# A change to a kernel

A Trainium2 kernel in Tile for eight cores. Each change is traced through the code before it is run; then its result is given, and at the end why.

## The inputs

From the reference program:

~~~python
kernel_name = 'mk_macaron_d1_jaxref_r8_1ec511'
~~~

The reference program's inputs, by name, type and shape, before any split over the cores:

~~~text
L0_attn_x: bfloat16 [2, 512, 512]
L0_attn_norm_w: bfloat16 [512]
L0_attn_in_proj_w: bfloat16 [18560, 512]
L0_attn_conv_w: bfloat16 [10240, 4]
L0_attn_conv_b: bfloat16 [10240]
L0_attn_dt_bias: bfloat16 [128]
L0_attn_A_log: bfloat16 [128]
L0_attn_Dp: bfloat16 [128]
L0_attn_gnorm_w: bfloat16 [8192]
L0_attn_out_proj_w: bfloat16 [512, 8192]
L0_ffn_A: bfloat16 [8, 16, 512]
L0_ffn_B: bfloat16 [8, 512, 16]
L0_ffn_Wr: bfloat16 [8, 512]
L0_ffn_br: bfloat16 [8]
~~~

## The kernel

This version passes the check below.

~~~python
import ml_dtypes
import numpy as np
from concourse import bass, mybir
BF = mybir.dt.bfloat16
F16 = mybir.dt.float16
F32 = mybir.dt.float32
ACT = mybir.ActivationFunctionType
ALU = mybir.AluOpType
AX = mybir.AxisListType
GROUPS = [list(range(8))]
EPS = 1e-5
NEG = -30000.0
A_FLOOR = -75.0
NRAW = 6
NREP = 5
def input_shard_spec():
    m = ("core_a", "core_b", "hbm")
    return {
        "L0_attn_x": (None, m, None),
        "L0_attn_dt_bias": (m,),
        "L0_attn_A_log": (m,),
        "L0_attn_Dp": (m,),
        "L0_attn_gnorm_w": (m,),
        "L0_attn_out_proj_w": (None, m),
    }
def _tables():
    t = {}
    t["ident"] = np.eye(128).astype(ml_dtypes.bfloat16)
    t["idr"] = np.repeat(np.eye(32), 4, axis=0).astype(ml_dtypes.bfloat16)
    t["ident16"] = np.eye(128).astype(np.float16)
    k = np.arange(128)
    t["tri"] = (k[:, None] <= k[None, :]).astype(np.float32)
    t["mask"] = (k[None, :] >= k[:, None]).astype(ml_dtypes.bfloat16)
    mv = np.zeros((128, 16, 128), np.float16)
    for p in range(2):
        for h in range(16):
            mv[p * 16 + h, h, :] = 1
    half = np.arange(64)
    mv[64:, :, :] = np.where((k // 2)[None, :] < half[:, None], NEG, 0.0).astype(np.float16)[:, None, :]
    t["mv"] = mv.reshape(128, 2048)
    st = np.zeros((128, 128), np.float16)
    st[32:64] = 1
    st[64:] = ((k // 2)[None, :] == half[:, None]).astype(np.float16)
    t["st"] = st
    sel = np.zeros((128, 4, 64), np.float32)
    for e in range(4):
        sel[k, e, e * 16 + k % 16] = 1
    t["sel"] = sel.reshape(128, 256).astype(ml_dtypes.bfloat16)
    return t
def kernel(tc, ins, outs):
    nc = tc.nc
    x_in = ins["L0_attn_x"]
    w_in = ins["L0_attn_in_proj_w"]
    w_out = ins["L0_attn_out_proj_w"]
    out = outs[0]
    tabs = {n: nc.inline_tensor(v, name=f"tab_{n}") for n, v in _tables().items()}
    with (
        tc.sbuf_pool(name="const", bufs=1) as cp,
        tc.tile_pool(name="dram", bufs=1, space=bass.MemoryType.DRAM) as dp,
        tc.psum_pool(name="psum", bufs=2) as pp,
    ):
        def ps_mm():
            return pp.tile([128, 512], F32, tag="mm", name="mm")
        def ps_tp(dt=BF, shape=(128, 1024)):
            return pp.tile(list(shape), dt, tag="tp", name="tp")
        def ps_q():
            return pp.tile([128, 512], F32, tag="q", name="q", bufs=4)
        early = tc.sbuf_pool(name="early", bufs=1)
        ep = early.__enter__()
        x0 = cp.tile([128, 512], BF, name="x0")
        nc.sync.dma_start(out=x0[:], in_=x_in[:, :, :].rearrange("b t d -> (b t) d"))
        an = ep.tile([128, 512], BF, name="an")
        nc.sync.dma_start(out=an[:], in_=ins["L0_ffn_A"][:, :, :].rearrange("h r d -> (h r) d"))
        bnat = ep.tile([128, 4, 8, 16], BF, name="bnat")
        for q in range(4):
            nc.sync.dma_start(
                out=bnat[:, q],
                in_=ins["L0_ffn_B"][:, q * 128 : (q + 1) * 128, :].rearrange("h p r -> p h r"),
            )
        pid = nc.sync.partition_id()
        ident = cp.tile([128, 128], BF, name="ident")
        nc.scalar.dma_start(out=ident[:], in_=tabs["ident"][:, :])
        wrn = ep.tile([8, 512], BF, name="wrn")
        nc.scalar.dma_start(out=wrn[:], in_=ins["L0_ffn_Wr"][:, :])
        nc.scalar.preload_act_table_set("natural_log_exp_and_others")
        br_b = cp.tile([128, 8], BF, name="br_b")
        nc.gpsimd.dma_start(out=br_b[:], in_=ins["L0_ffn_br"][:].partition_broadcast(128))
        nwb = ep.tile([128, 512], BF, name="nwb")
        nc.gpsimd.dma_start(out=nwb[:], in_=ins["L0_attn_norm_w"][:].partition_broadcast(128))
        dtb = cp.tile([128, 16], F32, name="dtb")
        nc.gpsimd.dma_start(out=dtb[:], in_=ins["L0_attn_dt_bias"][:].partition_broadcast(128))
        alog = cp.tile([128, 16], F32, name="alog")
        nc.gpsimd.dma_start(out=alog[:], in_=ins["L0_attn_A_log"][:].partition_broadcast(128))
        wdn = ep.tile([16, 512], BF, name="wdn")
        nc.sync.dma_start(out=wdn[:], in_=w_in[bass.ds(pid * 16 + 18432, 16), :])
        wn = []
        wn78 = cp.tile([128, 4, 2, 512], BF, tag="big", name="wn78")
        def load_w(pr):
            t = wn78[:, pr - 7] if pr > 6 else ep.tile([128, 2, 512], BF, name=f"wn{pr}")
            wn.append(t)
            if pr == 0:
                nc.sync.dma_start(out=t[:, 0], in_=w_in[bass.ds(pid * 128 + 16384, 128), :])
                return nc.sync.dma_start(out=t[:, 1], in_=w_in[bass.ds(pid * 128 + 17408, 128), :])
            base = 8192 + (pr - 1) * 256 if pr < 5 else (pr - 5) * 256
            return nc.sync.dma_start(
                out=t if pr > 6 else t[:], in_=w_in[bass.ds(pid * 1024 + base, 256), :].rearrange("(j p) d -> p j d", p=128)
            )
        for pr in range(7):
            load_w(pr)
            if pr == 4:
                tri = cp.tile([128, 128], F32, name="tri")
                nc.sync.dma_start(out=tri[:], in_=tabs["tri"][:, :])
        eps = cp.tile([128, 1], F32, name="eps")
        nc.vector.memset(eps[:], EPS)
        eps2 = cp.tile([128, 1], F32, name="eps2")
        nc.vector.memset(eps2[:], EPS * EPS)
        one = cp.tile([128, 1], F32, name="one")
        nc.vector.memset(one[:], 1.0)
        onebf = cp.tile([128, 1], BF, name="onebf")
        nc.vector.memset(onebf[:], 1.0)
        ones = cp.tile([128, 128], F32, name="ones")
        nc.gpsimd.memset(ones[:], 1.0)
        onesb = cp.tile([128, 128], BF, name="onesb")
        nc.gpsimd.memset(onesb[:], 1.0)
        nident = cp.tile([128, 128], BF, name="nident")
        nc.gpsimd.tensor_scalar(out=nident[:], in0=ident[:], scalar1=-1.0, scalar2=None, op0=ALU.mult)
        zeros = cp.tile([128, 128], BF, name="zeros")
        nc.gpsimd.memset(zeros[:], 0.0)
        E = mybir.EngineType
        sched = tc.manual_schedule(engines={E.PE, E.Activation, E.DVE, E.SP})
        sched.__enter__()
        def small(shape, name, dt=F32):
            return cp.tile(shape, dt, tag=f"sm_{name}", name=name, bufs=1)
        awt = cp.tile([128, 4, 136], BF, name="awt")
        bf8 = cp.tile([128, 512], BF, name="bf8")
        def ffn_low(pl, rstd, p0, n, key=""):
            r = slice(p0, p0 + n)
            lg = small([128, 8], "lg" + key)
            nc.vector.scalar_tensor_tensor(
                out=lg[r], in0=pl[r, 128:136], scalar=rstd[r], in1=br_b[r], op0=ALU.mult, op1=ALU.add
            )
            nmx = small([128, 1], "nmx" + key)
            nc.vector.reduce_max(nmx[r], lg[r], axis=AX.X, negate=True)
            e = small([128, 8], "e" + key)
            se = small([128, 1], "se" + key)
            nc.scalar.activation(e[r], lg[r], ACT.Exp, bias=nmx[r], accum_out=se[r])
            rs = small([128, 1], "rs" + key)
            lowr = small([128, 128], "lowr" + key)
            nc.vector.tensor_scalar(out=lowr[r], in0=pl[r, 0:128], scalar1=rstd[r], scalar2=None, op0=ALU.mult)
            nc.vector.reciprocal(rs[r], se[r])
            low = small([128, 128], "low" + key, BF)
            nc.vector.scalar_tensor_tensor(
                out=low[r].rearrange("p (h r) -> p h r", h=8),
                in0=lowr[r].rearrange("p (h r) -> p h r", h=8),
                scalar=rs[r],
                in1=e[r].unsqueeze(2).to_broadcast([n, 8, 16]),
                op0=ALU.mult,
                op1=ALU.mult,
            )
            return low
        def ffn(xt, p0, n, result):
            r = slice(p0, p0 + n)
            mv2 = ln_stats([xt[r]], r)
            z = small([128, 512], "z", BF)
            nc.vector.tensor_scalar(out=z[r], in0=xt[r], scalar1=mv2[r, 0:1], scalar2=None, op0=ALU.subtract)
            rstd = rsqrt(mv2[r, 1:2], r, "rstd", bias=eps[r])
            yield
            tp = ps_tp()
            tv = tp[:, 0 : 4 * n].rearrange("p (k t) -> p k t", k=4)
            for k in range(4):
                nc.tensor.transpose(tv[:, k], z[r, k * 128 : (k + 1) * 128], ident[r, p0 : p0 + n])
            zt = small([128, 4, 128], "zt", BF)
            nc.vector.tensor_copy(zt[:, :, 0:n], tv)
            yield
            pl = ps_tp(F32, (128, 512))
            for k in range(4):
                nc.tensor.matmul(pl[r, 0:136], zt[:, k, 0:n], awt[:, k, :], start=k == 0, stop=k == 3)
            low = ffn_low(pl, rstd, p0, n)
            yield
            tp = ps_tp()
            nc.tensor.transpose(tp[:, 0:n], low[r], ident[r, p0 : p0 + n])
            lt = small([128, 128], "lt", BF)
            nc.vector.tensor_copy(lt[:, 0:n], tp[:, 0:n])
            yield
            po = ps_tp(F32, (128, 512))
            nc.tensor.matmul(po[r, :], lt[:, 0:n], bf8[:], start=True, stop=True)
            result.append(po)
        wT = cp.tile([128, 4, 2320], BF, tag="wT", name="wT")
        def w_dt():
            tp = pp.tile([128, 1024], BF, tag="q", name="wtp", bufs=4)
            for k in range(4):
                nc.tensor.transpose(tp[:, k * 16 : (k + 1) * 16], wdn[:, k * 128 : (k + 1) * 128], ident[0:16, 0:16])
            nc.scalar.copy(wT[:, :, 2304:2320], tp[:, 0:64].rearrange("p (k c) -> p k c", k=4))
        def w_pair(pr, act, later=False):
            tp = pp.tile([128, 1024], BF, tag="q", name="wtp", bufs=4)
            tv = tp[:].rearrange("p (k c) -> p k c", k=4)
            for jj in range(2):
                for k in range(4):
                    nc.tensor.transpose(
                        tv[:, k, jj * 128 : (jj + 1) * 128], wn[pr][:, jj, k * 128 : (k + 1) * 128], ident[:]
                    )
            def evac():
                (nc.scalar.copy if act else nc.vector.tensor_copy)(wT[:, :, pr * 256 : (pr + 1) * 256], tv)
            return evac if later else evac()
        woT = cp.tile([128, 8, 512], BF, name="woT")
        def w_out_pair(kk):
            tp = pp.tile([128, 1024], BF, tag="q", name="wtp", bufs=4)
            for a in range(2):
                for q in range(4):
                    nc.tensor.transpose(
                        tp[:, a * 512 + q * 128 : a * 512 + (q + 1) * 128],
                        won[:, q, (kk + a) * 128 : (kk + a + 1) * 128],
                        ident[:],
                    )
            for a in range(2):
                nc.scalar.activation(
                    woT[:, kk + a], tp[:, a * 512 : (a + 1) * 512], ACT.Copy, scale=gn[:, kk + a : kk + a + 1]
                )
        def ln_stats(parts, r, key=""):
            s6 = small([128, 2, 6], "s6" + key)[:, 0 : len(parts)]
            mv2 = small([128, 2], "mv2" + key)
            for i, part in enumerate(parts):
                nc.vector.bn_stats(s6[r, i], part)
            nc.vector.bn_aggr(mv2[r], s6[r])
            return mv2
        def rsqrt(src, r, name, **kw):
            ln = small([128, 1], "l" + name)
            rt = small([128, 1], name)
            nc.scalar.activation(ln[r], src, ACT.Ln, **kw)
            nc.scalar.activation(rt[r], ln[r], ACT.Exp, scale=-0.5)
            return rt
        full = slice(0, 128)
        mv2 = ln_stats([x0[:]], full)
        d = small([128, 512], "z", BF)
        nc.vector.tensor_scalar(out=d[:], in0=x0[:], scalar1=mv2[:, 0:1], scalar2=None, op0=ALU.subtract)
        tp = ps_tp()
        tpv = tp[:, 0:512].rearrange("p (k c) -> p k c", k=4)
        for k in range(4):
            nc.tensor.transpose(tpv[:, k], an[:, k * 128 : (k + 1) * 128], ident[:])
        nc.scalar.copy(awt[:, :, 0:128], tpv)
        rstd = rsqrt(mv2[:, 1:2], full, "rstd", bias=eps[:])
        tp = ps_tp()
        tv = tp[:, 0:512].rearrange("p (k t) -> p k t", k=4)
        for k in range(4):
            nc.tensor.transpose(tv[:, k], d[:, k * 128 : (k + 1) * 128], ident[:])
        zt = small([128, 4, 128], "zt", BF)
        nc.vector.tensor_copy(zt[:], tv)
        tp = pp.tile([128, 1024], BF, tag="mm", name="mm")
        tpv = tp[:, 0:32].rearrange("p (k c) -> p k c", k=4)
        for k in range(4):
            nc.tensor.transpose(tpv[:, k], wrn[:, k * 128 : (k + 1) * 128], ident[0:8, 0:8])
        nc.scalar.copy(awt[:, :, 128:136], tpv)
        pl = ps_tp(F32, (128, 512))
        for k in range(4):
            nc.tensor.matmul(pl[:, 0:136], zt[:, k], awt[:, k, :], start=k == 0, stop=k == 3)
        low = ffn_low(pl, rstd, 0, 128)
        tp = ps_tp()
        for q in range(4):
            nc.tensor.transpose(tp[:, q * 128 : (q + 1) * 128], bnat[:, q].rearrange("p h r -> p (h r)"), ident[:])
        nc.scalar.activation(bf8[:], tp[:, 0:512], ACT.Copy, scale=8.0)
        po = ps_mm()
        nc.tensor.matmul(po[:], ident[:], x0[:], start=True, stop=False)
        w_dt()
        tp = ps_tp()
        nc.tensor.transpose(tp[:, 0:128], low[:], ident[:])
        lt = small([128, 128], "lt", BF)
        nc.vector.tensor_copy(lt[:], tp[:, 0:128])
        nc.tensor.matmul(po[:], lt[:], bf8[:], start=False, stop=True)
        w0 = w_pair(0, True, later=True)
        mv2 = ln_stats([po[:]], full)
        h = ep.tile([128, 512], BF, name="h")
        s = rsqrt(mv2[:, 1:2], full, "s", scale=1.0 + EPS, bias=eps2[:])
        w0()
        diag = ep.tile([128, 128], BF, name="diag")
        for i in range(2):
            sl = slice(i * 256, (i + 1) * 256)
            nc.vector.scalar_tensor_tensor(
                out=h[:, sl], in0=po[:, sl], scalar=mv2[:, 0:1], in1=nwb[:, sl], op0=ALU.subtract, op1=ALU.mult
            )
            if i == 0:
                nc.vector.tensor_scalar(out=diag[:], in0=ident[:], scalar1=s[:], scalar2=None, op0=ALU.mult)
        w1 = w_pair(1, True, later=True)
        hmine = cp.tile([128, 2, 4, 64], BF, name="hmine")
        for i in range(2):
            tp = ps_tp(F32, (128, 512))
            for k in range(2):
                kk = 2 * i + k
                nc.tensor.matmul(
                    tp[:, k * 128 : (k + 1) * 128], h[:, kk * 128 : (kk + 1) * 128], diag[:], start=True, stop=True
                )
            trigger = (nc.scalar.copy if i else nc.vector.tensor_copy)(
                hmine[:, :, 2 * i : 2 * i + 2, :].rearrange("p b k t -> p k b t"),
                tp[:, 0:256].rearrange("p (k b t) -> p k b t", k=2, b=2),
            )
        w1()
        rstd = rsqrt(mv2[:, 1:2], full, "rstd", bias=eps[:])
        trigger = trigger.ins
        def after_gather(dma):
            tc.add_manual_dep(
                dma.ins,
                trigger.name,
                mybir.DependencyInfo(mybir.DependencyClass.Sync, mybir.DependencyReason.DATA),
                reason="the gather goes first on the DMA engines",
            )
        def gtab(shape, dt, name, src, rows=slice(0, 128), pool=None):
            t = (pool or cp).tile(shape, dt, name=name)
            after_gather(nc.sync.dma_start(out=t[rows], in_=src))
            return t
        sttab = gtab([128, 128], F16, "sttab", tabs["st"][:, :])
        mktab = gtab([128, 128], F16, "mktab", tabs["mv"][64:128, 0:128], slice(64, 128))
        mvboth = cp.tile([128, 2, 16, 128], F16, tag="mv", name="mvboth")
        mvs = [mvboth[:, i] for i in range(2)]
        for t in mvs:
            after_gather(nc.sync.dma_start(out=t[0:32], in_=tabs["mv"][0:32, :].rearrange("p (h i) -> p h i", h=16)))
        mvtab = gtab(
            [64, 16, 128], F16, "mvtab", tabs["mv"][0:32, :].rearrange("p (h i) -> p h i", h=16), slice(32, 64)
        )
        ident16 = gtab([128, 128], F16, "ident16", tabs["ident16"][:, :])
        st = cp.tile([128, 8, 128], F16, name="st")
        for pr in range(7, 9):
            after_gather(load_w(pr))
        hT = cp.tile([128, 2, 8, 4, 64], BF, tag="hT", name="hT")
        with tc.collective(replica_groups=GROUPS, shared_outs=[hT[:]], sems=8) as cc:
            for b in range(2):
                inc = cc.remote_dma_broadcast_einops(
                    hT[:, b], hmine[:, b], remote_sem=cc.sems[b], repeat="R p k t -> S p R k t"
                )
            for b in range(2):
                cc.wait_inc(cc.sems[b], inc, acquire=[hT[:, b]])
        rp = small([128, 1], "rp")
        nc.vector.tensor_scalar(out=rp[:], in0=rstd[:], scalar1=1.0, scalar2=None, op0=ALU.add)
        rm = small([128, 1], "rm")
        nc.vector.tensor_scalar(
            out=rm[:], in0=rstd[:], scalar1=mv2[:, 0:1], scalar2=-1.0, op0=ALU.mult, op1=ALU.mult
        )
        res = cp.tile([128, 512], F32, name="res")
        nc.vector.tensor_scalar(
            out=res[:], in0=po[:], scalar1=rp[:], scalar2=rm[:], op0=ALU.mult, op1=ALU.add
        )
        res_hi = cp.tile([128, 512], BF, name="res_hi")
        nc.gpsimd.tensor_copy(res_hi[64:128], res[64:128])
        res_lo = cp.tile([128, 512], BF, name="res_lo")
        nc.gpsimd.tensor_tensor(out=res_lo[64:128], in0=res[64:128], in1=res_hi[64:128], op=ALU.subtract)
        nega = cp.tile([128, 16], F32, name="nega")
        nc.scalar.activation(nega[:], alog[:], ACT.Exp)
        for pr in range(2, 5):
            w_pair(pr, pr % 2 == 0)
        raws = []
        for i in range(NRAW):
            t = cp.tile([128, 515], BF, name=f"raw{i}")
            nc.gpsimd.memset(t[:, 0:3], 0.0)
            raws.append(t)
        nc.gpsimd.tensor_copy(st[:], sttab[:].unsqueeze(1).to_broadcast([128, 8, 128]))
        for t in mvs:
            nc.gpsimd.tensor_copy(t[64:128], mktab[64:128].unsqueeze(1).to_broadcast([64, 16, 128]))
        def dt_chain():
            pd = ps_mm()
            for q in range(8):
                b, c = divmod(q, 4)
                for hh in range(2):
                    for k in range(4):
                        nc.tensor.matmul(
                            pd[hh * 64 : (hh + 1) * 64, q * 16 : (q + 1) * 16],
                            hT[:, b, 2 * c + hh, k, :],
                            wT[:, k, 2304:2320],
                            start=k == 0,
                            stop=k == 3,
                        )
            pdv = pd[:, 0:128].rearrange("p (q h) -> p q h", q=8)
            z = dtile("dz")
            nc.vector.tensor_tensor(out=z[:], in0=pdv, in1=dtb[:].unsqueeze(1).to_broadcast([128, 8, 16]), op=ALU.add)
            az = dtile("daz")
            nc.scalar.activation(az[:], z[:], ACT.Abs)
            nc.scalar.activation(az[:], az[:], ACT.Exp, scale=-1.0)
            nc.scalar.activation(az[:], az[:], ACT.Ln, bias=one[:])
            yield
            dtv = dtile("dtv")
            nc.vector.scalar_tensor_tensor(out=dtv[:], in0=z[:], scalar=0.0, in1=az[:], op0=ALU.max, op1=ALU.add)
            av = dtile("av")
            nc.vector.tensor_tensor(
                out=av[:], in0=dtv[:], in1=nega[:].unsqueeze(1).to_broadcast([128, 8, 16]), op=ALU.mult
            )
            nc.vector.tensor_scalar(out=av[:], in0=av[:], scalar1=-1.0, scalar2=A_FLOOR, op0=ALU.mult, op1=ALU.max)
            lndt = dtile("lndt")
            nc.vector.tensor_scalar(out=lndt[:], in0=dtv[:], scalar1=1e-18, scalar2=None, op0=ALU.max)
            nc.scalar.activation(lndt[:], lndt[:], ACT.Ln)
            yield
            pc = ps_tp(F32, (128, 512))
            avf = av[:].rearrange("p q h -> p (q h)")
            nc.tensor.matmul(pc[:, 0:128], tri[:], avf, start=True, stop=True)
            nc.tensor.matmul(pc[:, 128:256], ones[:], avf, start=True, stop=True)
            pcv = pc[:, 0:256].rearrange("p (s q h) -> p s q h", s=2, q=8)
            yield
            acs = dtile("acs")
            nc.vector.tensor_copy(acs[:], pcv[:, 0])
            jp = dtile("jp")
            nc.vector.tensor_tensor(out=jp[:], in0=lndt[:], in1=acs[:], op=ALU.subtract)
            pk = wp.tile([128, 8, 64], F16, name="pk")
            nc.vector.tensor_copy(pk[:, :, 0:16], jp[:])
            nc.vector.tensor_tensor(out=pk[:, :, 16:32], in0=jp[:], in1=pk[:, :, 0:16], op=ALU.subtract)
            nc.vector.tensor_copy(pk[:, :, 32:48], acs[:])
            nc.vector.tensor_tensor(out=pk[:, :, 48:64], in0=acs[:], in1=pk[:, :, 32:48], op=ALU.subtract)
            ei = dtile("ei", BF)
            nc.scalar.activation(ei[:], acs[:], ACT.Exp)
            nc.scalar.activation(dA[:], pcv[:, 1], ACT.Exp)
            nc.vector.tensor_tensor(out=dec[:], in0=jp[:], in1=pcv[:, 1], op=ALU.add)
            yield
            tpk = ps_tp(F16)
            for q in range(8):
                nc.tensor.transpose(tpk[0:64, q * 128 : (q + 1) * 128], pk[:, q, :], ident16[:])
            nc.scalar.copy(ipT[32:64], tpk[32:64, :].rearrange("p (q j) -> p q j", q=8))
            nc.vector.tensor_copy(st[0:32], tpk[0:32, :].rearrange("p (q j) -> p q j", q=8))
            nc.scalar.activation(dec[:], dec[:], ACT.Exp)
            tpe = ps_tp()
            for q in range(8):
                nc.tensor.transpose(tpe[0:16, q * 128 : (q + 1) * 128], ei[:, q, :], ident[:])
            eT = wp.tile([128, 16, 128], BF, tag="E", name="eT", bufs=3)[0:16, 0:8]
            yield
            nc.vector.tensor_copy(eT[:], tpe[0:16, :].rearrange("p (q j) -> p q j", q=8))
            nc.sync.dma_start(out=e_d[:, :, :].rearrange("q h i -> h q i"), in_=eT[:])
        def rhs_h(k, b):
            return hT[:, b, :, k, :]
        def in_proj(j, b, ps):
            for k in range(4):
                nc.tensor.matmul(
                    ps[:].rearrange("p (r t) -> p r t", r=8),
                    wT[:, k, j * 128 : (j + 1) * 128],
                    rhs_h(k, b),
                    start=k == 0,
                    stop=k == 3,
                )
            return ps
        raw_d = {}
        count = [0]
        def pre_conv(j, b, act=False):
            ps = in_proj(j, b, ps_mm())
            raw = raws[count[0] % NRAW]
            count[0] += 1
            (nc.scalar.copy if act else nc.vector.tensor_copy)(raw[:, 3:515], ps[:])
            d = dp.tile([32, 4, 515], BF, name=f"raw_d{j}_{b}")
            nc.sync.dma_start(out=d[:, :, :].rearrange("c g t -> g c t"), in_=raw[:])
            raw_d[j, b] = d
        reps = {}
        def load_rep(j, b):
            d = raw_d[j, b][:, :, :]
            t = wp.tile([128, 2060], BF, tag="rep", name="rep", bufs=NREP)
            nc.sync.dma_start(
                out=t[:, 0:2057], in_=bass.AP(d.tensor, d.offset, [[2060, 32], [1, 4], [1, 2057]])
            )
            reps[j, b] = t
        def conv(j, b, dst):
            ps = ps_mm()
            t = reps[j, b]
            for g in range(4):
                nc.tensor.matmul(
                    ps[g * 32 : (g + 1) * 32, :],
                    dg[:, j * 4 + g, :],
                    t[:, g * 515 : g * 515 + 512],
                    start=True,
                    stop=True,
                )
            nc.scalar.activation(dst, ps[:], ACT.Silu, bias=cb[:, j : j + 1])
        bcT = cp.tile([128, 2, 2, 512], BF, name="bcT")
        btok = cp.tile([128, 2, 3, 128], BF, name="btok")
        cbm = cp.tile([128, 2, 4, 128], BF, name="cbm")
        def bc_stage(b):
            tp = ps_tp()
            for c in range(3):
                nc.tensor.transpose(tp[:, c * 128 : (c + 1) * 128], bcT[:, b, 0, c * 128 : (c + 1) * 128], ident[:])
            nc.vector.tensor_copy(btok[:, b], tp[:, 0:384].rearrange("p (c n) -> p c n", c=3))
            ps = ps_tp(F32, (128, 512))
            for c in range(4):
                sl = slice(c * 128, (c + 1) * 128)
                nc.tensor.matmul(ps[:, sl], bcT[:, b, 0, sl], bcT[:, b, 1, sl], start=True, stop=True)
            nc.vector.tensor_tensor(
                out=cbm[:, b],
                in0=ps[:].rearrange("p (c i) -> p c i", c=4),
                in1=mask[:].unsqueeze(1).to_broadcast([128, 4, 128]),
                op=ALU.mult,
            )
        hidT = [cp.tile([128, 512], BF, name=f"hidT{j}") for j in range(8)]
        hid = [cp.tile([128, 4, 1024], BF, tag="hid0", name="hid0")]
        sg = [cp.tile([128, 8, 512], BF, tag="sg0", name="sg0")]
        def hid_tok(j, b):
            tp = ps_tp()
            for c in range(4):
                nc.tensor.transpose(tp[:, c * 128 : (c + 1) * 128], hidT[j][:, c * 128 : (c + 1) * 128], ident[:])
            nc.vector.tensor_copy(
                hid[b][:, :, j * 128 : (j + 1) * 128], tp[:, 0:512].rearrange("p (c n) -> p c n", c=4)
            )
        def gate(j, b):
            ps = in_proj(10 + j, b, ps_mm() if b else ps_q())
            nc.scalar.activation(
                sg[b][:, j].rearrange("p (t r i) -> p r t i", r=8, t=4),
                ps[:].rearrange("p (r t i) -> p r t i", r=8, t=4),
                ACT.Silu,
            )
        M = [[None] * 4, [None] * 4]
        Cs = [[None] * 4, [None] * 4]
        prev = [[[None, None] for _ in range(4)] for _ in range(2)]
        hs_of = {}
        def seg_rows(q):
            nc.vector.tensor_tensor(
                out=mvs[q % 2][32:64],
                in0=mvtab[32:64],
                in1=ipT[32:64, q].unsqueeze(1).to_broadcast([32, 16, 128]),
                op=ALU.mult,
            )
        def seg(q):
            b, c = divmod(q, 4)
            m = wp.tile([128, 16, 128], BF, tag="M", name="M", bufs=8)
            M[b][c] = m
            for n in range(4):
                ps = ps_q()
                nc.tensor.matmul(ps[:], st[:, q, :], mvs[q % 2][:, n * 4 : (n + 1) * 4, :], start=True, stop=True)
                nc.scalar.activation(m[:, n * 4 : (n + 1) * 4, :], ps[:].rearrange("p (h i) -> p h i", h=4), ACT.Exp)
        def mask_cb(b, c):
            m = M[b][c]
            nc.vector.tensor_tensor(
                out=m[:], in0=m[:], in1=cbm[:, b, c].unsqueeze(1).to_broadcast([128, 16, 128]), op=ALU.mult
            )
        def scaled_c_load(b, c):
            e = wp.tile([128, 16, 128], BF, tag="E", name="E", bufs=3)
            nc.sync.dma_start(out=e[:], in_=e_d[4 * b + c].partition_broadcast(128))
            Cs[b][c] = e
        def scaled_c(b, c, eng=None):
            e = Cs[b][c]
            (eng or nc.vector).tensor_tensor(
                out=e[:],
                in0=e[:],
                in1=bcT[:, b, 1, c * 128 : (c + 1) * 128].unsqueeze(1).to_broadcast([128, 16, 128]),
                op=ALU.mult,
            )
        def state_scale(b, c, n):
            hs = wp.tile([128, 8, 64], BF, tag="hs", name="hs", bufs=3)
            hs_of[b, c, n] = hs
            nc.gpsimd.tensor_tensor(
                out=hs[:],
                in0=hid[b][:, c, n * 512 : (n + 1) * 512].rearrange("p (h e) -> p h e", h=8),
                in1=dec[:, 4 * b + c, n * 8 : (n + 1) * 8].unsqueeze(2).to_broadcast([128, 8, 64]),
                op=ALU.mult,
            )
        def state(b, c, n):
            if c > 0:
                t = wp.tile([128, 8, 64], BF, tag="pvt", name="pvt", bufs=2)
                nc.gpsimd.tensor_tensor(
                    out=t[:],
                    in0=prev[b][c][n][:].rearrange("p (h e) -> p h e", h=8),
                    in1=dA[:, 4 * b + c, n * 8 : (n + 1) * 8].unsqueeze(2).to_broadcast([128, 8, 64]),
                    op=ALU.mult,
                )
            pv = wp.tile([128, 512], BF, tag=f"prev{n}", name="prev", bufs=3)
            ps = ps_q()
            nc.tensor.matmul(
                ps[:], btok[:, b, c], hs_of[b, c, n][:].rearrange("p h e -> p (h e)"), start=True, stop=True
            )
            if c == 0:
                nc.vector.tensor_copy(pv[:], ps[:])
            else:
                nc.vector.tensor_tensor(
                    out=pv[:], in0=ps[:], in1=t[:].rearrange("p h e -> p (h e)"), op=ALU.add
                )
            prev[b][c + 1][n] = pv
        sq = {}
        def ymix(b, j):
            y = ps_q()
            for c in range(4):
                for kind in range(2 if c else 1):
                    for hh in range(2):
                        hd = 2 * j + hh
                        o = y[hh * 64 : (hh + 1) * 64, c * 128 : (c + 1) * 128]
                        cols = slice(hd * 64, (hd + 1) * 64)
                        if kind:
                            lhs = prev[b][c][j // 4][:, (hd % 8) * 64 : (hd % 8 + 1) * 64]
                        else:
                            lhs = hid[b][:, c, cols]
                        rhs = (M[b][c], Cs[b][c])[kind]
                        nc.tensor.matmul(o, lhs, rhs[:, hd, :], start=kind == 0, stop=kind == (1 if c else 0))
            yd = wp.tile([128, 512], BF, tag="yd", name="yd", bufs=2)
            nc.vector.scalar_tensor_tensor(
                out=yd[:], in0=hidT[j][:], scalar=dcol[:, j : j + 1], in1=y[:], op0=ALU.mult, op1=ALU.add
            )
            nc.vector.tensor_tensor(
                out=sg[b][:, j].rearrange("p (t r i) -> p t r i", r=8, t=4),
                in0=yd[:].rearrange("p (r t i) -> p t r i", r=8, t=4),
                in1=sg[b][:, j].rearrange("p (t r i) -> p t r i", r=8, t=4),
                op=ALU.mult,
            )
        def square(b, j):
            t = wp.tile([128, 512], BF, tag="sq", name="sq", bufs=3)
            nc.scalar.activation(t[:], sg[b][:, j], ACT.Square)
            sq[b, j] = t
        def sumsq(b, j, pq):
            if j == 0:
                nc.tensor.matmul(pq[:, 0:4], zeros[:], zeros[:, 0:4], start=True, stop=False)
            for tt in range(4):
                nc.tensor.matmul(
                    pq[:, tt : tt + 1],
                    sq[b, j][:, tt * 128 : (tt + 1) * 128],
                    onesb[:, 0:1],
                    start=False,
                    stop=j == 7 and tt == 3,
                )
        def tok(t, j, tt):
            return t[:, j, tt * 128 : (tt + 1) * 128]
        def rms(pq):
            lr = small([128, 4], "lr")
            rr = small([128, 4], "rr")
            nc.scalar.activation(lr[:], pq[:, 0:4], ACT.Ln, scale=1.0 / 1024, bias=eps[:])
            nc.scalar.activation(rr[:], lr[:], ACT.Exp, scale=-0.5)
            return rr
        def exchange(rb, send, stream):
            with tc.collective(replica_groups=GROUPS, shared_outs=[rb], sems=1, stream=stream) as cc:
                (rs,) = cc.sems
                inc = cc.remote_dma_broadcast_einops(
                    rb, send, remote_sem=rs, rearrange="R (S i) t f -> S (R i) t f"
                )
                cc.wait_inc(rs, inc, acquire=[rb])
        def final_last(x2, ps_out):
            r = slice(0, 64)
            key = "f"
            cols = [slice(0, 256), slice(256, 512)]
            h0 = slice(0, 256)
            def residual(dst):
                for i, part in enumerate((res_hi, res_lo)):
                    for hf in range(2):
                        nc.tensor.matmul(
                            dst[hf][r, h0], ident[64:128, 64:128], part[64:128, cols[hf]], start=i == 0, stop=False
                        )
            def ranks(dst, stop):
                for hf in range(2):
                    for e in range(4):
                        nc.tensor.matmul(
                            dst[hf][r, h0],
                            sel[:, e, :],
                            rall[:, 1, e, cols[hf]],
                            start=False,
                            stop=stop and e == 3,
                        )
            residual(x2)
            yield
            ranks(x2, True)
            xo = [ps_out(), ps_out()]
            residual(xo)
            mv2 = ln_stats([x2[0][r, h0], x2[1][r, h0]], r, key)
            z = small([64, 512], "z" + key, BF)
            nc.vector.tensor_scalar(
                out=z[r, cols[0]], in0=x2[0][r, h0], scalar1=mv2[r, 0:1], scalar2=None, op0=ALU.subtract
            )
            nc.scalar.activation(z[r, cols[1]], x2[1][r, h0], ACT.Identity, bias=mv2[r, 0:1], scale=-1.0)
            rstd = rsqrt(mv2[r, 1:2], r, "rstd" + key, bias=eps[r])
            tp = ps_tp(F32, (128, 512))
            tv = tp[:, 0:256].rearrange("p (k t) -> p k t", k=4)
            for k in range(4):
                nc.tensor.matmul(
                    tv[:, k],
                    z[r, k * 128 : (k + 1) * 128],
                    (ident if k < 2 else nident)[r, r],
                    start=True,
                    stop=True,
                )
            zt = small([128, 4, 64], "zt" + key, BF)
            nc.vector.tensor_copy(zt[:], tv)
            pl = ps_tp(F32, (128, 512))
            for k in range(4):
                nc.tensor.matmul(pl[r, 0:136], zt[:, k], awt[:, k, :], start=k == 0, stop=k == 3)
            low = ffn_low(pl, rstd, 0, 64, key)
            x2 = xo
            ranks(x2, False)
            tp = ps_tp()
            nc.tensor.transpose(tp[:, 0:64], low[r], ident[r, r])
            lt = small([128, 64], "lt" + key, BF)
            nc.vector.tensor_copy(lt[:], tp[:, 0:64])
            for hf in range(2):
                nc.tensor.matmul(x2[hf][r, h0], lt[:], bf8[:, cols[hf]], start=False, stop=True)
            fs = small([64, 512], "z" + key, BF)
            nc.vector.tensor_copy(fs[:, h0], x2[0][r, h0])
            nc.scalar.copy(fs[:, cols[1]], x2[1][r, h0])
            fp = cp.tile([64, 8, 512], BF, tag="hid0", name="fp")
            with tc.collective(replica_groups=GROUPS, shared_outs=[fp[:]], sems=1, stream="f1") as cc:
                (rs,) = cc.sems
                inc = cc.remote_dma_broadcast_einops(fp[:], fs[:], remote_sem=rs, repeat="R p f -> S p R f")
                cc.wait_inc(rs, inc, acquire=[fp[:]])
            nc.sync.dma_start(out=out[1].rearrange("(r p) f -> p r f", p=64), in_=fp[:])
        x2 = res
        fsend = cp.tile([128, 512], BF, name="fsend")
        def final(b):
            r = slice(b * 64, (b + 1) * 64)
            ps = ps_tp(F32, (128, 512))
            for g in range(2):
                for e in range(2):
                    o = b * 64 + g * 32
                    nc.tensor.matmul(
                        ps[o : o + 32, :], sel[:, e, 0:32], rall[:, b, 2 * g + e, :], start=e == 0, stop=e == 1
                    )
            nc.vector.tensor_tensor(out=x2[r], in0=ps[r, :], in1=res[r], op=ALU.add)
            got = []
            yield from ffn(x2, b * 64, 64, got)
            nc.vector.tensor_tensor(out=fsend[r], in0=got[0][r, :], in1=x2[r], op=ALU.add)
            with tc.collective(replica_groups=GROUPS, shared_outs=[fin[r]], sems=1, stream="f0") as cc:
                (rs,) = cc.sems
                inc = cc.remote_dma_broadcast_einops(fin[r], fsend[r], remote_sem=rs, repeat="R p f -> S p R f")
                cc.wait_inc(rs, inc, acquire=[fin[r]])
            nc.sync.dma_start(out=out[b].rearrange("(r p) f -> p r f", p=64), in_=fin[r])
        pre_conv(0, 0)
        pre_conv(1, 0)
        w_pair(5, False)
        w_pair(6, True)
        early.__exit__(None, None, None)
        late = tc.sbuf_pool(name="late", bufs=1, reuse_waits="tile")
        wp = late.__enter__()
        def dtile(name, dt=F32):
            return wp.tile([128, 8, 16], dt, name=name)
        dA = cp.tile([128, 8, 16], F32, name="dA")
        dec = cp.tile([128, 8, 16], F32, name="dec")
        e_d = dp.tile([8, 16, 128], BF, name="e_d")
        ipT = wp.tile([64, 8, 128], F16, name="ipT")
        dtc = dt_chain()
        next(dtc)
        cwr = cp.tile([128, 40], BF, name="cwr")
        cbb = cp.tile([128, 10], BF, name="cbb")
        for off, mul, j, n in ((8192, 128, 0, 1), (9216, 128, 1, 1), (0, 1024, 2, 8)):
            rows = bass.ds(pid * mul + off, n * 128)
            nc.sync.dma_start(
                    out=cwr[:, j * 4 : (j + n) * 4],
                    in_=ins["L0_attn_conv_w"][rows, :].rearrange("(a c) i -> (c i) a", c=32),
                )
            nc.sync.dma_start(
                    out=cbb[:, j : j + n], in_=ins["L0_attn_conv_b"][rows].rearrange("(j p) -> p j", p=128)
                )
        idr = cp.tile([128, 32], BF, name="idr")
        nc.sync.dma_start(out=idr[:], in_=tabs["idr"][:, :])
        mask = cp.tile([128, 128], BF, name="mask")
        nc.sync.dma_start(out=mask[:], in_=tabs["mask"][:, :])
        gnb = cp.tile([128, 8], BF, name="gnb")
        nc.sync.dma_start(out=gnb[:], in_=ins["L0_attn_gnorm_w"][:].rearrange("(k p) -> p k", p=128))
        dcb = cp.tile([128, 8], BF, name="dcb")
        for hh in range(2):
            nc.sync.dma_start(
                    out=dcb[hh * 64 : (hh + 1) * 64, :],
                    in_=ins["L0_attn_Dp"][:].rearrange("(j t) -> t j", t=2)[hh].partition_broadcast(64),
                )
        sel = cp.tile([128, 4, 64], BF, name="sel")
        nc.sync.dma_start(out=sel[:], in_=tabs["sel"][:, :].rearrange("p (e m) -> p e m", e=4))
        dg = cp.tile([128, 40, 32], BF, name="dg")
        nc.gpsimd.tensor_tensor(
            out=dg[:],
            in0=idr[:].unsqueeze(1).to_broadcast([128, 40, 32]),
            in1=cwr[:].unsqueeze(2).to_broadcast([128, 40, 32]),
            op=ALU.mult,
        )
        cb = cp.tile([128, 10], F32, name="cb")
        nc.gpsimd.tensor_copy(cb[:], cbb[:])
        gn = cp.tile([128, 8], F32, name="gn")
        nc.gpsimd.tensor_copy(gn[:], gnb[:])
        dcol = cp.tile([128, 8], F32, name="dcol")
        nc.gpsimd.tensor_copy(dcol[:], dcb[:])
        pre_conv(0, 1)
        next(dtc)
        pre_conv(1, 1)
        w7 = w_pair(7, True, later=True)
        w8 = w_pair(8, True, later=True)
        next(dtc)
        next(dtc)
        load_rep(0, 0)
        pre_conv(2, 0)
        next(dtc)
        load_rep(1, 0)
        seg_rows(0)
        pre_conv(3, 0)
        for _ in dtc:
            pass
        w7()
        w8()
        pre_conv(4, 0)
        pre_conv(5, 0)
        won = cp.tile([128, 4, 1024], BF, tag="big", name="won")
        nc.sync.dma_start(out=won[:], in_=w_out[:, :].rearrange("(q p) k -> p q k", p=128))
        load_rep(0, 1)
        load_rep(1, 1)
        for q in range(8):
            if q < 7:
                seg_rows(q + 1)
            seg(q)
            pre_conv(*((6 + q, 0) if q < 4 else (q - 2, 1)))
            if q == 1:
                for c in range(1, 4):
                    scaled_c_load(0, c)
        load_rep(2, 0)
        load_rep(3, 0)
        nc.scalar.preload_act_table_set("silu_and_others")
        gate(0, 0)
        gate(1, 0)
        conv(0, 0, bcT[:, 0, 0])
        conv(1, 0, bcT[:, 0, 1])
        load_rep(4, 0)
        load_rep(5, 0)
        gate(2, 0)
        bc_stage(0)
        conv(0, 1, bcT[:, 1, 0])
        conv(1, 1, bcT[:, 1, 1])
        load_rep(6, 0)
        load_rep(7, 0)
        gate(3, 0)
        bc_stage(1)
        for j in range(8):
            conv(2 + j, 0, hidT[j][:])
            if j < 6:
                load_rep(*((8 + j, 0) if j < 2 else (j, 1)))
            if j < 4:
                gate(4 + j, 0)
            else:
                pre_conv(j + 2, 1, act=True)
            if j:
                hid_tok(j - 1, 0)
            if j == 4:
                for c in range(3):
                    state_scale(0, c, 0)
            if j >= 5:
                state(0, j - 5, 0)
            if j % 2 == 0:
                mask_cb(0, j // 2)
            elif j < 6:
                scaled_c(0, (j + 1) // 2)
        hid_tok(7, 0)
        for c in range(3):
            state_scale(0, c, 1)
        w_out_pair(0)
        w_out_pair(2)
        w_out_pair(4)
        w_out_pair(6)
        hid.append(cp.tile([128, 4, 1024], BF, tag="big", name="hid1"))
        sg.append(cp.tile([128, 8, 512], BF, tag="mv", name="sg1"))
        pq = ps_q()
        for j in range(9):
            if 1 <= j <= 3:
                state(0, j - 1, 1)
            if j < 8:
                ymix(0, j)
                gate(j, 1)
                conv(2 + j, 1, hidT[j][:])
                if j < 4:
                    load_rep(6 + j, 1)
            if j:
                hid_tok(j - 1, 1)
            if j < 8:
                square(0, j)
            if j % 2 == 1:
                mask_cb(1, j // 2)
            if j == 4:
                for c in range(3):
                    state_scale(1, c, 0)
            if j >= 6:
                state(1, j - 6, 0)
            if 0 < j < 8:
                sumsq(0, j - 1, pq)
        nc.scalar.preload_act_table_set("natural_log_exp_and_others")
        for c in range(3):
            state_scale(1, c, 1)
        for c in range(1, 4):
            scaled_c_load(1, c)
        rall = cp.tile([128, 2, 4, 512], BF, tag="wT", name="rall")
        fin = cp.tile([128, 8, 512], BF, tag="hT", name="fin")
        send = wp.tile([128, 2060], BF, tag="rep", name="send", bufs=NREP)
        sendv = send[:, 0:2048].rearrange("p (t f) -> p t f", t=4)
        for tt in range(4):
            ps = ps_mm()
            for j in range(8):
                nc.tensor.matmul(ps[:], tok(sg[0], j, tt), woT[:, j, :], start=j == 0, stop=j == 7)
            if tt == 0:
                sumsq(0, 7, pq)
                rr = rms(pq)
            nc.scalar.activation(sendv[:, tt], ps[:], ACT.Copy, scale=rr[:, tt : tt + 1])
            if tt == 0:
                scaled_c(1, 1)
                scaled_c(1, 2)
            else:
                state(1, tt - 1, 1)
            if tt == 1:
                scaled_c(1, 3)
            if tt == 2:
                ymix(1, 0)
        exchange(rall[:, 0], sendv, "a0")
        square(1, 0)
        fin0 = final(0)
        acc = [ps_mm(), ps_mm(), ps_q()]
        pq = ps_q()
        def out_step(j):
            for tt in range(3):
                nc.tensor.matmul(acc[tt][:], tok(sg[1], j, tt), woT[:, j, :], start=j == 0, stop=j == 7)
            sumsq(1, j, pq)
        for j in range(8):
            if j:
                ymix(1, j)
                square(1, j)
            if j in (3, 5, 6):
                next(fin0)
            if j > 1:
                out_step(j - 2)
        out_step(6)
        next(fin0)
        out_step(7)
        for _ in fin0:
            pass
        rr = rms(pq)
        last = [ps_q(), ps_q()]
        for j in range(8):
            for hf in range(2):
                nc.tensor.matmul(
                    last[hf][:, 0:256],
                    tok(sg[1], j, 3),
                    woT[:, j, hf * 256 : (hf + 1) * 256],
                    start=j == 0,
                    stop=j == 7,
                )
        send = wp.tile([128, 2060], BF, tag="rep", name="send", bufs=NREP)
        sendv = send[:, 0:2048].rearrange("p (t f) -> p t f", t=4)
        parts = [(acc[0][:], sendv[:, 0], 0), (acc[1][:], sendv[:, 1], 1), (acc[2][:], sendv[:, 2], 2)]
        parts += [(last[hf][:, 0:256], sendv[:, 3, hf * 256 : (hf + 1) * 256], 3) for hf in range(2)]
        for i, (src, dst, tt) in enumerate(parts):
            if i in (1, 3):
                nc.vector.tensor_scalar(out=dst, in0=src, scalar1=rr[:, tt : tt + 1], scalar2=None, op0=ALU.mult)
            else:
                nc.scalar.activation(dst, src, ACT.Copy, scale=rr[:, tt : tt + 1])
        exchange(rall[:, 1], sendv, "a1")
        for _ in final_last([ps_mm(), ps_mm()], ps_q):
            pass
        sched.__exit__(None, None, None)
        late.__exit__(None, None, None)
~~~

## The check

Each version is built for the chip and then run in the instruction-level simulator with its race detector on. The run must end, and the outputs must be finite and agree with the reference within bounds. A version can fail by a data race, a semaphore race, a deadlock, NaN or inf, wrong values, a read of memory that it has not written, or a refusal by the build. The simulator fills memory that was never written with NaN and refuses most reads of bytes that still belong to an earlier tile. Tile gives a tile its slot at its first write; tiles of one tag take their slots in the order in which the code first writes them, while other ready work may be reordered; a deadlock over slots is found when the kernel is built. The race detector takes semaphore waits and drains, with what follows from them, as order. Queue order serves between TensorE's matmuls and transposes, except in the row-tile case below; on another engine it does not order a compute instruction's write after an earlier compute instruction's read, whatever the distance. It also counts as data races, when nothing orders them, two engines on one PSUM bank and 32-partition quadrant, reads included; two matmuls from different row tiles of one tiling mode into one bank and quadrant; and two Pool instructions in which different Q7 cores both read or both write the same 16 partitions, the cores being counted from each operand's start partition. A wait on an engine's compute instruction covers its earlier compute instructions. Most reads of SBUF or PSUM bytes last written under another tensor's name are refused, padding included.

## Change 1, to the kernel above

~~~diff
--- before.py
+++ after.py
@@ -170,7 +170,7 @@
             for k in range(4):
                 nc.tensor.transpose(tv[:, k], z[r, k * 128 : (k + 1) * 128], ident[r, p0 : p0 + n])
             zt = small([128, 4, 128], "zt", BF)
-            nc.vector.tensor_copy(zt[:, :, 0:n], tv)
+            nc.scalar.copy(zt[:, :, 0:n], tv)
             yield
             pl = ps_tp(F32, (128, 512))
             for k in range(4):
@@ -213,9 +213,11 @@
                         ident[:],
                     )
             for a in range(2):
-                nc.scalar.activation(
-                    woT[:, kk + a], tp[:, a * 512 : (a + 1) * 512], ACT.Copy, scale=gn[:, kk + a : kk + a + 1]
-                )
+                src, gsc = tp[:, a * 512 : (a + 1) * 512], gn[:, kk + a : kk + a + 1]
+                if a == 0:
+                    nc.scalar.activation(woT[:, kk + a], src, ACT.Copy, scale=gsc)
+                else:
+                    nc.vector.tensor_scalar(out=woT[:, kk + a], in0=src, scalar1=gsc, scalar2=None, op0=ALU.mult)
         def ln_stats(parts, r, key=""):
             s6 = small([128, 2, 6], "s6" + key)[:, 0 : len(parts)]
             mv2 = small([128, 2], "mv2" + key)
@@ -270,15 +272,14 @@
         mv2 = ln_stats([po[:]], full)
         h = ep.tile([128, 512], BF, name="h")
         s = rsqrt(mv2[:, 1:2], full, "s", scale=1.0 + EPS, bias=eps2[:])
+        diag = ep.tile([128, 128], BF, name="diag")
+        nc.scalar.activation(diag[:], ident[:], ACT.Copy, scale=s[:])
         w0()
-        diag = ep.tile([128, 128], BF, name="diag")
         for i in range(2):
             sl = slice(i * 256, (i + 1) * 256)
             nc.vector.scalar_tensor_tensor(
                 out=h[:, sl], in0=po[:, sl], scalar=mv2[:, 0:1], in1=nwb[:, sl], op0=ALU.subtract, op1=ALU.mult
             )
-            if i == 0:
-                nc.vector.tensor_scalar(out=diag[:], in0=ident[:], scalar1=s[:], scalar2=None, op0=ALU.mult)
         w1 = w_pair(1, True, later=True)
         hmine = cp.tile([128, 2, 4, 64], BF, name="hmine")
         for i in range(2):
@@ -293,7 +294,11 @@
                 tp[:, 0:256].rearrange("p (k b t) -> p k b t", k=2, b=2),
             )
         w1()
+        w_pair(2, False)
+        w_pair(3, False)
         rstd = rsqrt(mv2[:, 1:2], full, "rstd", bias=eps[:])
+        w_pair(4, True)
+        w_pair(5, False)
         trigger = trigger.ins
         def after_gather(dma):
             tc.add_manual_dep(
@@ -343,8 +348,6 @@
         nc.gpsimd.tensor_tensor(out=res_lo[64:128], in0=res[64:128], in1=res_hi[64:128], op=ALU.subtract)
         nega = cp.tile([128, 16], F32, name="nega")
         nc.scalar.activation(nega[:], alog[:], ACT.Exp)
-        for pr in range(2, 5):
-            w_pair(pr, pr % 2 == 0)
         raws = []
         for i in range(NRAW):
             t = cp.tile([128, 515], BF, name=f"raw{i}")
@@ -405,15 +408,19 @@
             nc.scalar.activation(dA[:], pcv[:, 1], ACT.Exp)
             nc.vector.tensor_tensor(out=dec[:], in0=jp[:], in1=pcv[:, 1], op=ALU.add)
             yield
-            tpk = ps_tp(F16)
-            for q in range(8):
-                nc.tensor.transpose(tpk[0:64, q * 128 : (q + 1) * 128], pk[:, q, :], ident16[:])
-            nc.scalar.copy(ipT[32:64], tpk[32:64, :].rearrange("p (q j) -> p q j", q=8))
-            nc.vector.tensor_copy(st[0:32], tpk[0:32, :].rearrange("p (q j) -> p q j", q=8))
-            nc.scalar.activation(dec[:], dec[:], ACT.Exp)
             tpe = ps_tp()
             for q in range(8):
                 nc.tensor.transpose(tpe[0:16, q * 128 : (q + 1) * 128], ei[:, q, :], ident[:])
+            tpk = [pp.tile([128, 1024], F16, tag="q", name="tpk", bufs=4) for _ in range(2)]
+            for q in range(8):
+                nc.tensor.transpose(tpk[q // 4][0:64, (q % 4) * 128 : (q % 4 + 1) * 128], pk[:, q, :], ident16[:])
+            for i in range(2):
+                sl = slice(i * 4, i * 4 + 4)
+                nc.scalar.copy(ipT[32:64, sl], tpk[i][32:64, 0:512].rearrange("p (q j) -> p q j", q=4))
+            for i in (1, 0):
+                sl = slice(i * 4, i * 4 + 4)
+                nc.vector.tensor_copy(st[0:32, sl], tpk[i][0:32, 0:512].rearrange("p (q j) -> p q j", q=4))
+            nc.scalar.activation(dec[:], dec[:], ACT.Exp)
             eT = wp.tile([128, 16, 128], BF, tag="E", name="eT", bufs=3)[0:16, 0:8]
             yield
             nc.vector.tensor_copy(eT[:], tpe[0:16, :].rearrange("p (q j) -> p q j", q=8))
@@ -704,7 +711,6 @@
             nc.sync.dma_start(out=out[b].rearrange("(r p) f -> p r f", p=64), in_=fin[r])
         pre_conv(0, 0)
         pre_conv(1, 0)
-        w_pair(5, False)
         w_pair(6, True)
         early.__exit__(None, None, None)
         late = tc.sbuf_pool(name="late", bufs=1, reuse_waits="tile")
@@ -764,16 +770,16 @@
         next(dtc)
         load_rep(0, 0)
         pre_conv(2, 0)
+        pre_conv(3, 0, act=True)
         next(dtc)
         load_rep(1, 0)
         seg_rows(0)
-        pre_conv(3, 0)
+        pre_conv(4, 0)
+        w7()
+        w8()
+        pre_conv(5, 0)
         for _ in dtc:
             pass
-        w7()
-        w8()
-        pre_conv(4, 0)
-        pre_conv(5, 0)
         won = cp.tile([128, 4, 1024], BF, tag="big", name="won")
         nc.sync.dma_start(out=won[:], in_=w_out[:, :].rearrange("(q p) k -> p q k", p=128))
         load_rep(0, 1)
@@ -813,6 +819,8 @@
                 pre_conv(j + 2, 1, act=True)
             if j:
                 hid_tok(j - 1, 0)
+            if j < 4:
+                w_out_pair(2 * j)
             if j == 4:
                 for c in range(3):
                     state_scale(0, c, 0)
@@ -825,10 +833,6 @@
         hid_tok(7, 0)
         for c in range(3):
             state_scale(0, c, 1)
-        w_out_pair(0)
-        w_out_pair(2)
-        w_out_pair(4)
-        w_out_pair(6)
         hid.append(cp.tile([128, 4, 1024], BF, tag="big", name="hid1"))
         sg.append(cp.tile([128, 8, 512], BF, tag="mv", name="sg1"))
         pq = ps_q()
@@ -893,10 +897,12 @@
             if j:
                 ymix(1, j)
                 square(1, j)
-            if j in (3, 5, 6):
+            if j in (5, 6):
                 next(fin0)
             if j > 1:
                 out_step(j - 2)
+            if j == 3:
+                next(fin0)
         out_step(6)
         next(fin0)
         out_step(7)
~~~

### Trace

1. Hunks in order.
 - `ffn`: the evacuation of `tv` into `zt` moves from DVE to ACT (tag tp PSUM, tag sm_zt).
 - `w_out_pair`: half a=1 goes to DVE `tensor_scalar` (tag q PSUM, `gn`, `woT`).
 - `diag` moves to ACT, before `w0()`.
 - `w_pair(2..5)` move up, just after `w1()` and around `rstd`; pair 5 leaves its place after `pre_conv(1, 0)`.
 - `dt_chain`: `tpe` now precedes `tpk`, and `tpk` becomes two F16 tiles of tag q.
 - `pre_conv(3, 0)` moves to ACT and earlier; `w7()`, `w8()`, `pre_conv(4/5, 0)` come before the end of `dtc`.
 - `w_out_pair(2*j)` moves into the conv loop for j<4.
 - The first `next(fin0)` moves to after `out_step(1)`.

2. `zt` on ACT. Is `nc.scalar.copy(zt[:, :, 0:n], tv)` legal and complete? It takes [128,4,64] of bf16 PSUM into SBUF; ScalarE reads any dtype in PSUM. The reader `zt[:, k, 0:n]` takes exactly those columns, and Tile places the semaphore on the new producer. Copy belongs to every table set, as the Trainium skill on ScalarE says of cheap functions, so the natural_log_exp set keeps it valid.

3. `w_out_pair`. Two engines now read one bank of `tp`: columns 0:512 by ACT, 512:1024 by DVE. 1024 bf16 elements are 2048 bytes, one bank, and all four quadrants are shared, so an unordered pair would be a PSUM race. The pair is inside one tile, and Tile's bank-overlap tracker serializes any two engines on one bank of a tensor, so the DVE read waits for the ACT read. DVE has one PSUM input and an fp32 `[128,1]` SBUF scalar, output bf16 to SBUF: legal. The slot is freed only after both readers.

4. `diag`. `s` is written by the Exp inside `rsqrt` on ACT and read as `scale=s[:]` by the next ACTIVATE. Queue order does not cover that read, but Tile tracks read-after-write and adds the wait. `ident` was loaded long before, and the reader is the matmul with `diag[:]`, printed later. `ep` is still open, since `early.__exit__` comes much further on. The product s·ident is the same value.

5. `w_pair(2..5)` early. Are the sources present? `for pr in range(7): load_w(pr)` appends `wn[0..6]` and starts their DMAs on SP before the manual schedule, none depending on the gather. `wT` columns 512:1536 are disjoint from pairs 0 and 1. Slots of tag q, 4 deep: w_dt 0, w0 1, w1 2, w2 3, w3 0, w4 1, w5 2, w6 3. Before w3 needs slot 0, w_dt's ACT copy is already issued; w4 needs w0's evacuation and w5 needs w1's, both issued earlier. No PE transpose waits on something behind it.

6. Does the insertion disturb names? `w_pair` assigns only locals, so `trigger`, `mv2` and `po` survive. `trigger` is still the i=1 ACT copy of `hmine`, and `trigger = trigger.ins` follows. `rstd` is still written before `rp`. The removed `w_pair(5, False)` leaves `w_pair(6, True)` ahead of `early.__exit__`, so all `ep` readers are issued before the pool closes. Gate 10 and 11 read pair 5 much later.

7. `dt_chain` PSUM. Live tag q tiles at the fifth `next(dtc)`: w7 and w8 are transposed but not evacuated, then two `tpk`: four, with `bufs=4`. Continuing the order: w7 0, w8 1, tpk0 2 (after w5), tpk1 3 (after w6). w5 and w6 have evacuations already issued on DVE and ACT. Does the next user, `seg(0)`'s `ps_q`, meet a held slot? `w7()` and `w8()` are issued on ACT before the q loop. No cycle over slots.

8. `tpk` contents. For q=0 transposes write tile 0 columns 0:128; q=3 writes 384:512; q=4 writes tile 1 columns 0:128; q=7 writes 384:512. Readers take `[..., 0:512]`, all written, on rows 0:64. `ipT[32:64, sl]` gets q 0:4 and 4:8; `st[0:32, sl]` likewise. `st` was first filled by Pool, and Tile orders the overwrite. ACT reads rows 32:64 and DVE rows 0:32, different quadrants; if Tile serializes anyway, DVE follows ACT in program order although DVE takes tile 1 first, so no loop forms. An F16 tile of 1024 elements is 2 KiB, one bank.

9. `tpe`. It holds a tp slot from stage 5 until `eT` is copied at the end of `dtc`. tp has 2 slots; between lie `pre_conv(4/5)` on tag mm and w7/w8 evacuations. No tp request falls between, and `pc` was read in stage 4. `eT` (tag E) is first written there, before any `scaled_c_load`, and its DMA to `e_d` precedes those loads.

10. `pre_conv` order. The raw count remains (0,0),(1,0),(0,1),(1,1),(2,0),(3,0),(4,0),(5,0), so (3,0) uses raws[5] and (4,0) raws[0] once more, with the DMA read ordered by Tile. mm: (4,0) reuses the slot of (2,0), whose DVE copy precedes the `st` copies. `seg_rows(0)` on DVE waits for the ACT `ipT` copies, which wait on PE transposes issued earlier. `in_proj` for j=2..5 needs pairs 1 and 2, both evacuated.

11. Conv loop. `w_out_pair(0,2,4,6)` at j=0..3 needs `won`, whose DMA was issued before the q loop and waits only on the w7/w8 transposes of `wn78`. `gn` is a Pool copy made earlier. `hid1` (tag big) is first written in the following loop, after the last read of `won`. Each j uses one gate and one wtp slot of q, each evacuated in the same trip. `woT` is read only after both loops.

12. `fin0`. Advances: j=3, j=5, j=6, after `out_step(6)`, then the drain: same four `next` calls and stage order. sq has 3 buffers: `square(1,3)` needs the slot of j=0, freed by `out_step(0)` at j=2. Tag q at j=5 holds acc[2], pq and y: three of four. ACT runs square5, `zt` copy, square6; PE transposes need only DVE's `z`, so no circular wait.

13. No fault was found. The riskiest accesses are the two `tpk` tiles beside unevacuated w7 and w8, closed by `bufs=4` and `w7()`/`w8()` before `seg(0)`, and the shared bank in `w_out_pair`, closed by Tile's same-bank ordering within one tile. The forecast is that the version passes.

Verdict before the run: it passes the check (chance of passing: 91 in 100).

### Result

The version passed the check.

## Why change 1 passed

A near version deadlocked:

~~~text
concourse.bass_interp.DeadlockException: Deadlock detected!
Tile rall_1554 (needed by I-1933, InstRemoteDMABroadcastHostgenTriggerAnt from kernel.py::620) is waiting for a slot of tag 'wT' of pool 'const' (bufs=1); all of that tag's slots are held by wT_169.
Tile fin_1555 (needed by I-1899, InstRemoteDMABroadcastHostgenTriggerAnt from kernel.py::707) is waiting for a slot of tag 'hT' of pool 'const' (bufs=1); all of that tag's slots are held by hT_337.
Tile fp_2011 (needed by I-2013, InstRemoteDMABroadcastHostgenTriggerAnt from kernel.py::687) is waiting for a slot of tag 'hid0' of pool 'const' (bufs=1); all of that tag's slots are held by hid0_383.
[cut]
~~~

From that version to this one:

~~~diff
--- before.py
+++ after.py
@@ -215,5 +215,5 @@
             for a in range(2):
                 src, gsc = tp[:, a * 512 : (a + 1) * 512], gn[:, kk + a : kk + a + 1]
-                if kk < 4:
+                if a == 0:
                     nc.scalar.activation(woT[:, kk + a], src, ACT.Copy, scale=gsc)
                 else:
@@ -820,4 +820,6 @@
             if j:
                 hid_tok(j - 1, 0)
+            if j < 4:
+                w_out_pair(2 * j)
             if j == 4:
                 for c in range(3):
@@ -844,5 +846,4 @@
                 if j < 4:
                     load_rep(6 + j, 1)
-                    w_out_pair(2 * j)
             if j:
                 hid_tok(j - 1, 1)
~~~

The most fragile place is tag `big` with one slot: `won` holds it, and `name="hid1"` takes it at its first write, the DVE copy in `hid_tok(0, 1)` at j=1 of the second loop. That copy waits for the last read of `won`. Here `w_out_pair(2 * j)` under `if j < 4:` stands in the conv loop, so all four calls come before that write.

The near version made these calls in the second loop, leaving `w_out_pair(4)` and `w_out_pair(6)` for j=2 and j=3. The in-order DVE stream stops at the j=1 copy. Tag q, `bufs=4`, then fills: `pq`, then at j=2 the PSUM of `state(0, 1, 1)`, `y` and the wtp of `w_out_pair(4)`, the last three waiting for DVE. At j=3 `state(0, 2, 1)` needs a fifth slot, ahead of `w_out_pair(6)` on the PE. `won` is never released.

The printed message names `rall`, `fin` and `fp`, held up by `wT`, `hT` and `hid0`. These are likely tiles stranded downstream; the entry for `big` would lie in the cut part. The deciding rule is that a tile gets its slot at its first write, in written order, and the build finds the cycle. Nothing reached a chip.

The trace in hindsight. The forecast was right. Step 11 decided it: "`hid1` (tag big) is first written in the following loop, after the last read of `won`" is the very order that the near version broke. Step 13 ranked other accesses as riskiest and left this one out, but step 11 had already closed it.

Recounted: tag q order in steps 5 and 7, the fifth `next(dtc)`, `raws[5]` and `raws[0]`, the mm reuse, the four `next(fin0)` calls. 

The pass settles in the checker the doubts over the shared bank in `w_out_pair`, the two `tpk` tiles beside w7 and w8, and the moved `zt` and `diag`. The chip was not run.

To carry over. When calls that read a tile move across loops, and a later tile shares its single-slot tag, find the later tile's first write and check that every read of the earlier tile is issued before it, counting the PSUM slots that stay held behind the blocked engine.
